# DLRM CIN tower: evacuation of each phase split in two, semaphores for the kept half and the stacked copy, new product-ring numbering and event placement

A Trainium2 kernel in raw Bass, reviewed for correctness before it was run.

## The reference

~~~python
import numpy as np
import jax
import jax.numpy as jnp
def _softmax(x, axis=-1):
    return jax.nn.softmax(x, axis=axis)
def _gelu(x):
    return jax.nn.gelu(x, approximate=True)
def _silu(x):
    return jax.nn.silu(x)
def _sigmoid(x):
    return jax.nn.sigmoid(x)
def _layernorm(x, axis=-1, eps=1e-05):
    m = jnp.mean(x, axis=axis, keepdims=True)
    v = jnp.var(x, axis=axis, keepdims=True)
    return (x - m) / jnp.sqrt(v + eps)
def _scatter_add(tgt, idx, src, axis=0):
    return tgt.at[idx].add(src)
def _segment_sum(src, seg, n):
    return jax.ops.segment_sum(src, seg, n)
kernel_name = 'mk_dlrm_tower_d1_rec_r8_6a2ced'
def setup_inputs(seed: int=0):
    np.random.seed(seed)
    _w = jnp.asarray
    def _rec_inputs():
        import jax
        import jax.numpy as jnp
        _tk = jax.random.key(seed)
        dense_ctx = jax.random.normal(jax.random.fold_in(_tk, 190), (2048, 16), jnp.float32)
        ids = jnp.stack([jax.random.randint(jax.random.fold_in(_tk, 200 + f), (2048,), 0, v, jnp.int32) for f, v in enumerate([125000, 125000, 1250, 12500, 125000, 12500, 12500, 125000, 1250, 125000, 125000, 1000, 12500, 12500, 1000, 1250, 125000, 125000, 12500, 1000, 1000, 12500, 12500, 125000, 1000, 12500, 1250, 1250, 1250, 125000, 1000, 1000, 125000, 125000, 12500, 125000, 12500, 12500, 1250])], axis=1)
        tbl_0 = 0.05 * jax.random.normal(jax.random.fold_in(_tk, 500 + 0), (125000, 16), jnp.float32)
        tbl_1 = 0.05 * jax.random.normal(jax.random.fold_in(_tk, 500 + 1), (125000, 16), jnp.float32)
        tbl_2 = 0.05 * jax.random.normal(jax.random.fold_in(_tk, 500 + 2), (1250, 16), jnp.float32)
        tbl_3 = 0.05 * jax.random.normal(jax.random.fold_in(_tk, 500 + 3), (12500, 16), jnp.float32)
        tbl_4 = 0.05 * jax.random.normal(jax.random.fold_in(_tk, 500 + 4), (125000, 16), jnp.float32)
        tbl_5 = 0.05 * jax.random.normal(jax.random.fold_in(_tk, 500 + 5), (12500, 16), jnp.float32)
        tbl_6 = 0.05 * jax.random.normal(jax.random.fold_in(_tk, 500 + 6), (12500, 16), jnp.float32)
        tbl_7 = 0.05 * jax.random.normal(jax.random.fold_in(_tk, 500 + 7), (125000, 16), jnp.float32)
        tbl_8 = 0.05 * jax.random.normal(jax.random.fold_in(_tk, 500 + 8), (1250, 16), jnp.float32)
        tbl_9 = 0.05 * jax.random.normal(jax.random.fold_in(_tk, 500 + 9), (125000, 16), jnp.float32)
        tbl_10 = 0.05 * jax.random.normal(jax.random.fold_in(_tk, 500 + 10), (125000, 16), jnp.float32)
        tbl_11 = 0.05 * jax.random.normal(jax.random.fold_in(_tk, 500 + 11), (1000, 16), jnp.float32)
        tbl_12 = 0.05 * jax.random.normal(jax.random.fold_in(_tk, 500 + 12), (12500, 16), jnp.float32)
        tbl_13 = 0.05 * jax.random.normal(jax.random.fold_in(_tk, 500 + 13), (12500, 16), jnp.float32)
        tbl_14 = 0.05 * jax.random.normal(jax.random.fold_in(_tk, 500 + 14), (1000, 16), jnp.float32)
        tbl_15 = 0.05 * jax.random.normal(jax.random.fold_in(_tk, 500 + 15), (1250, 16), jnp.float32)
        tbl_16 = 0.05 * jax.random.normal(jax.random.fold_in(_tk, 500 + 16), (125000, 16), jnp.float32)
        tbl_17 = 0.05 * jax.random.normal(jax.random.fold_in(_tk, 500 + 17), (125000, 16), jnp.float32)
        tbl_18 = 0.05 * jax.random.normal(jax.random.fold_in(_tk, 500 + 18), (12500, 16), jnp.float32)
        tbl_19 = 0.05 * jax.random.normal(jax.random.fold_in(_tk, 500 + 19), (1000, 16), jnp.float32)
        tbl_20 = 0.05 * jax.random.normal(jax.random.fold_in(_tk, 500 + 20), (1000, 16), jnp.float32)
        tbl_21 = 0.05 * jax.random.normal(jax.random.fold_in(_tk, 500 + 21), (12500, 16), jnp.float32)
        tbl_22 = 0.05 * jax.random.normal(jax.random.fold_in(_tk, 500 + 22), (12500, 16), jnp.float32)
        tbl_23 = 0.05 * jax.random.normal(jax.random.fold_in(_tk, 500 + 23), (125000, 16), jnp.float32)
        tbl_24 = 0.05 * jax.random.normal(jax.random.fold_in(_tk, 500 + 24), (1000, 16), jnp.float32)
        tbl_25 = 0.05 * jax.random.normal(jax.random.fold_in(_tk, 500 + 25), (12500, 16), jnp.float32)
        tbl_26 = 0.05 * jax.random.normal(jax.random.fold_in(_tk, 500 + 26), (1250, 16), jnp.float32)
        tbl_27 = 0.05 * jax.random.normal(jax.random.fold_in(_tk, 500 + 27), (1250, 16), jnp.float32)
        tbl_28 = 0.05 * jax.random.normal(jax.random.fold_in(_tk, 500 + 28), (1250, 16), jnp.float32)
        tbl_29 = 0.05 * jax.random.normal(jax.random.fold_in(_tk, 500 + 29), (125000, 16), jnp.float32)
        tbl_30 = 0.05 * jax.random.normal(jax.random.fold_in(_tk, 500 + 30), (1000, 16), jnp.float32)
        tbl_31 = 0.05 * jax.random.normal(jax.random.fold_in(_tk, 500 + 31), (1000, 16), jnp.float32)
        tbl_32 = 0.05 * jax.random.normal(jax.random.fold_in(_tk, 500 + 32), (125000, 16), jnp.float32)
        tbl_33 = 0.05 * jax.random.normal(jax.random.fold_in(_tk, 500 + 33), (125000, 16), jnp.float32)
        tbl_34 = 0.05 * jax.random.normal(jax.random.fold_in(_tk, 500 + 34), (12500, 16), jnp.float32)
        tbl_35 = 0.05 * jax.random.normal(jax.random.fold_in(_tk, 500 + 35), (125000, 16), jnp.float32)
        tbl_36 = 0.05 * jax.random.normal(jax.random.fold_in(_tk, 500 + 36), (12500, 16), jnp.float32)
        tbl_37 = 0.05 * jax.random.normal(jax.random.fold_in(_tk, 500 + 37), (12500, 16), jnp.float32)
        tbl_38 = 0.05 * jax.random.normal(jax.random.fold_in(_tk, 500 + 38), (1250, 16), jnp.float32)
        _rk = jax.random.fold_in(_tk, 7)
        W_top1 = 0.0606339 * jax.random.normal(jax.random.fold_in(_tk, 801), (272, 512), jnp.float32)
        W_top2 = 0.0441942 * jax.random.normal(jax.random.fold_in(_tk, 802), (512, 256), jnp.float32)
        W_top3 = 0.0625 * jax.random.normal(jax.random.fold_in(_tk, 803), (256, 1), jnp.float32)
        b_top1 = jnp.zeros((512,), jnp.float32)
        b_top2 = jnp.zeros((256,), jnp.float32)
        return (dense_ctx, ids, tbl_0, tbl_1, tbl_2, tbl_3, tbl_4, tbl_5, tbl_6, tbl_7, tbl_8, tbl_9, tbl_10, tbl_11, tbl_12, tbl_13, tbl_14, tbl_15, tbl_16, tbl_17, tbl_18, tbl_19, tbl_20, tbl_21, tbl_22, tbl_23, tbl_24, tbl_25, tbl_26, tbl_27, tbl_28, tbl_29, tbl_30, tbl_31, tbl_32, tbl_33, tbl_34, tbl_35, tbl_36, tbl_37, tbl_38, W_top1, b_top1, W_top2, b_top2, W_top3)
    dense_ctx, ids, tbl_0, tbl_1, tbl_2, tbl_3, tbl_4, tbl_5, tbl_6, tbl_7, tbl_8, tbl_9, tbl_10, tbl_11, tbl_12, tbl_13, tbl_14, tbl_15, tbl_16, tbl_17, tbl_18, tbl_19, tbl_20, tbl_21, tbl_22, tbl_23, tbl_24, tbl_25, tbl_26, tbl_27, tbl_28, tbl_29, tbl_30, tbl_31, tbl_32, tbl_33, tbl_34, tbl_35, tbl_36, tbl_37, tbl_38, W_top1, b_top1, W_top2, b_top2, W_top3 = _rec_inputs()
    def _L0_rec_setup():
        import jax, jax.numpy as jnp
        import numpy as np
        B, F0, D = (256, 39, 16)
        LAYER_SIZES = [128, 128, 128]
        key = jax.random.key(seed)
        ks = jax.random.split(key, 1 + 2 * len(LAYER_SIZES))
        inputs = jax.random.normal(ks[0], (B, F0, D), dtype=jnp.float32)
        out = {'inputs': inputs}
        field_nums = [F0]
        for i, size in enumerate(LAYER_SIZES):
            fk = field_nums[-1]
            fan_in = F0 * fk
            scale = np.sqrt(2.0 / (fan_in + size)).astype(np.float32)
            out[f'w{i}'] = jax.random.normal(ks[1 + 2 * i], (F0, fk, size), dtype=jnp.float32) * scale
            out[f'b{i}'] = jnp.zeros((size,), dtype=jnp.float32)
            field_nums.append(size // 2)
        return out
    _L0_rec_all = _L0_rec_setup()
    _L0_rec_in = {k: v for k, v in _L0_rec_all.items() if k in ('w0', 'w1', 'w2', 'b0', 'b1', 'b2')}
    del _L0_rec_all
    return {'dense_ctx': dense_ctx, 'ids': ids, 'tbl_0': tbl_0, 'tbl_1': tbl_1, 'tbl_2': tbl_2, 'tbl_3': tbl_3, 'tbl_4': tbl_4, 'tbl_5': tbl_5, 'tbl_6': tbl_6, 'tbl_7': tbl_7, 'tbl_8': tbl_8, 'tbl_9': tbl_9, 'tbl_10': tbl_10, 'tbl_11': tbl_11, 'tbl_12': tbl_12, 'tbl_13': tbl_13, 'tbl_14': tbl_14, 'tbl_15': tbl_15, 'tbl_16': tbl_16, 'tbl_17': tbl_17, 'tbl_18': tbl_18, 'tbl_19': tbl_19, 'tbl_20': tbl_20, 'tbl_21': tbl_21, 'tbl_22': tbl_22, 'tbl_23': tbl_23, 'tbl_24': tbl_24, 'tbl_25': tbl_25, 'tbl_26': tbl_26, 'tbl_27': tbl_27, 'tbl_28': tbl_28, 'tbl_29': tbl_29, 'tbl_30': tbl_30, 'tbl_31': tbl_31, 'tbl_32': tbl_32, 'tbl_33': tbl_33, 'tbl_34': tbl_34, 'tbl_35': tbl_35, 'tbl_36': tbl_36, 'tbl_37': tbl_37, 'tbl_38': tbl_38, 'W_top1': W_top1, 'b_top1': b_top1, 'W_top2': W_top2, 'b_top2': b_top2, 'W_top3': W_top3, 'L0_rec_w0': _L0_rec_in['w0'], 'L0_rec_w1': _L0_rec_in['w1'], 'L0_rec_w2': _L0_rec_in['w2'], 'L0_rec_b0': _L0_rec_in['b0'], 'L0_rec_b1': _L0_rec_in['b1'], 'L0_rec_b2': _L0_rec_in['b2']}
def reference(dense_ctx, ids, tbl_0, tbl_1, tbl_2, tbl_3, tbl_4, tbl_5, tbl_6, tbl_7, tbl_8, tbl_9, tbl_10, tbl_11, tbl_12, tbl_13, tbl_14, tbl_15, tbl_16, tbl_17, tbl_18, tbl_19, tbl_20, tbl_21, tbl_22, tbl_23, tbl_24, tbl_25, tbl_26, tbl_27, tbl_28, tbl_29, tbl_30, tbl_31, tbl_32, tbl_33, tbl_34, tbl_35, tbl_36, tbl_37, tbl_38, W_top1, b_top1, W_top2, b_top2, W_top3, L0_rec_w0, L0_rec_w1, L0_rec_w2, L0_rec_b0, L0_rec_b1, L0_rec_b2):
    import jax
    import jax.numpy as jnp
    def _L0_rec_ref(inputs, w0, w1, w2, b0, b1, b2):
        import jax, jax.numpy as jnp
        import numpy as np
        B, F0, D = (256, 39, 16)
        LAYER_SIZES = [128, 128, 128]
        x0 = inputs
        xk = inputs
        params = [(w0, b0), (w1, b1), (w2, b2)]
        n_layers = len(params)
        direct = []
        for idx, (W, b) in enumerate(params):
            z = jnp.einsum('bhd,bkd,hks->bsd', x0, xk, W) + b[None, :, None]
            z = jax.nn.relu(z)
            if idx != n_layers - 1:
                half = z.shape[1] // 2
                xk = z[:, :half, :]
                direct.append(z[:, half:, :])
            else:
                direct.append(z)
        logit = jnp.sum(jnp.concatenate(direct, axis=1), axis=-1)
        return logit
    e = jnp.stack([tbl_0[ids[:, 0]], tbl_1[ids[:, 1]], tbl_2[ids[:, 2]], tbl_3[ids[:, 3]], tbl_4[ids[:, 4]], tbl_5[ids[:, 5]], tbl_6[ids[:, 6]], tbl_7[ids[:, 7]], tbl_8[ids[:, 8]], tbl_9[ids[:, 9]], tbl_10[ids[:, 10]], tbl_11[ids[:, 11]], tbl_12[ids[:, 12]], tbl_13[ids[:, 13]], tbl_14[ids[:, 14]], tbl_15[ids[:, 15]], tbl_16[ids[:, 16]], tbl_17[ids[:, 17]], tbl_18[ids[:, 18]], tbl_19[ids[:, 19]], tbl_20[ids[:, 20]], tbl_21[ids[:, 21]], tbl_22[ids[:, 22]], tbl_23[ids[:, 23]], tbl_24[ids[:, 24]], tbl_25[ids[:, 25]], tbl_26[ids[:, 26]], tbl_27[ids[:, 27]], tbl_28[ids[:, 28]], tbl_29[ids[:, 29]], tbl_30[ids[:, 30]], tbl_31[ids[:, 31]], tbl_32[ids[:, 32]], tbl_33[ids[:, 33]], tbl_34[ids[:, 34]], tbl_35[ids[:, 35]], tbl_36[ids[:, 36]], tbl_37[ids[:, 37]], tbl_38[ids[:, 38]]], axis=1)
    z = _L0_rec_ref(e, L0_rec_w0, L0_rec_w1, L0_rec_w2, L0_rec_b0, L0_rec_b1, L0_rec_b2)
    z = z.reshape(z.shape[0], -1)
    h = jnp.concatenate([z, dense_ctx], axis=1)
    h = jnp.maximum(h @ W_top1 + b_top1, 0.0)
    h = jnp.maximum(h @ W_top2 + b_top2, 0.0)
    y = h @ W_top3
    return y
_drawn_inputs = setup_inputs
def setup_inputs(seed=0):
    import zlib
    import numpy as np
    out = dict(_drawn_inputs(seed))
    spreads = {'b_top1': (0.0, 2.0),
     'b_top2': (0.0, 2.0),
     'L0_rec_b0': (0.0, 0.35),
     'L0_rec_b1': (0.0, 0.532),
     'L0_rec_b2': (0.0, 0.8)}
    factors = {'tbl_0': 8.0,
     'tbl_1': 8.0,
     'tbl_2': 8.0,
     'tbl_3': 8.0,
     'tbl_4': 8.0,
     'tbl_5': 8.0,
     'tbl_6': 8.0,
     'tbl_7': 8.0,
     'tbl_8': 8.0,
     'tbl_9': 8.0,
     'tbl_10': 8.0,
     'tbl_11': 8.0,
     'tbl_12': 8.0,
     'tbl_13': 8.0,
     'tbl_14': 8.0,
     'tbl_15': 8.0,
     'tbl_16': 8.0,
     'tbl_17': 8.0,
     'tbl_18': 8.0,
     'tbl_19': 8.0,
     'tbl_20': 8.0,
     'tbl_21': 8.0,
     'tbl_22': 8.0,
     'tbl_23': 8.0,
     'tbl_24': 8.0,
     'tbl_25': 8.0,
     'tbl_26': 8.0,
     'tbl_27': 8.0,
     'tbl_28': 8.0,
     'tbl_29': 8.0,
     'tbl_30': 8.0,
     'tbl_31': 8.0,
     'tbl_32': 8.0,
     'tbl_33': 8.0,
     'tbl_34': 8.0,
     'tbl_35': 8.0,
     'tbl_36': 8.0,
     'tbl_37': 8.0,
     'tbl_38': 8.0,
     'L0_rec_w0': 8.0,
     'L0_rec_w1': 6.216,
     'L0_rec_w2': 4.698,
     'dense_ctx': 8.0}
    for name, (base, spread) in spreads.items():
        noise = np.random.default_rng([zlib.crc32(name.encode()), seed]).standard_normal(out[name].shape)
        drawn = base * np.exp(spread * noise) if base else spread * noise
        out[name] = jnp.asarray(drawn.astype(out[name].dtype))
    for name, factor in factors.items():
        out[name] = (out[name] * factor).astype(out[name].dtype)
    return out
~~~

## The kernel before

This version passed the check below.

~~~python
from contextlib import ExitStack
import numpy as np
import concourse.bass as bass
from concourse import mybir
FIELDS, DIM, BATCH = 39, 16, 2048
SIZE = 128
KEPT = SIZE // 2
ROWS = 128
BLOCKS = BATCH // ROWS
HALF = DIM // 2 * ROWS
BLOCK_COLS = DIM * ROWS
BANK = 512
SHIFTS = FIELDS // 2 + 1
SHORT_0, LAST_0 = 3, 6
FIRST_SHIFT = {0: 0, 1: 4, 2: 8, 4: 12, 5: 16}
SHORT_K = 10
CONTEXT, TOP1, TOP2 = 16, 512, 256
UNITS = {0: 7, 1: 20, 2: 20}
UNITS_0, UNITS_K = UNITS[0], UNITS[1]
GROUPS = [(0, 1), (2, 3), (4, 5), (6, 7), (8, 9), (10,), (11, 12), (13, 14), (15, 16), (17, 18), (19,)]
SPLIT = {0: (1, SHORT_0, 5), 1: (1, 4, 7, SHORT_K, 12, 14, 17), 2: (1, 4, 7, SHORT_K, 12, 14, 17)}
P_RING, PART_RING, PAIR_RING = 4, 2, 4
LAG = 1
EVAC_AT = 3
def rows_of(layer, t):
    if t == (SHORT_0 if layer == 0 else SHORT_K):
        return 32 if layer == 0 else 64
    return 128
def first_field(t):
    return 2 * t - (t > SHORT_K)
class Unit:
    def __init__(self, layer, t, phase, n, s):
        self.layer, self.t, self.phase, self.n = layer, t, phase, n
        self.rows = rows_of(layer, t)
        self.split = t in SPLIT[layer]
        self.s = s
class Section:
    def __init__(self, phases, last=False, first=False):
        self.phases, self.units, self.first = phases, [], first
        s = 0
        for ph, (layer, half) in enumerate(phases):
            for t in range(UNITS[layer]):
                self.units.append(Unit(layer, t, ph, len(self.units), s))
                s += self.units[-1].split
        self.splits = s
        self.n_shift = 0 if last else len(self.units)
        self.s_shift = 0 if last else s
        self.tail = [Unit(1, t, -1, t - UNITS_K, sum(x < t for x in SPLIT[1]) - len(SPLIT[1]))
                     for t in range(UNITS_K)]
    def at(self, phase, t):
        return next(u.n for u in self.units if u.phase == phase and u.t == t)
    def needs_last_phase(self, phase):
        if phase == 0:
            return False
        layer, half = self.phases[phase]
        return self.phases[phase - 1] == (layer - 1, half)
    def p_slot(self, u):
        return u.n % P_RING if u.n < 0 else (u.n - self.n_shift) % P_RING
    def part_slot(self, u):
        return u.s % PART_RING if u.n < 0 else (u.s - self.s_shift) % PART_RING
    def before(self, u, slot, chosen):
        known = ([] if self.first else self.tail) + self.units
        same = [x for x in known if x.n < u.n and chosen(x) and slot(x) == slot(u)]
        return same[-1] if same else None
A, B = 0, 1
FIRST = Section([(0, A), (1, A)], first=True)
LOOP = Section([(0, B), (2, A), (1, B), (0, A), (2, B), (1, A)])
LAST = Section([(0, B), (2, A), (1, B), (2, B)], last=True)
def counts_before(section, j):
    if section is FIRST:
        return 0, 0, 0
    return (j * len(LOOP.units) + len(FIRST.units), j * LOOP.splits + FIRST.splits,
            j * len(LOOP.phases) + len(FIRST.phases))
def halves_before(section, phase, j):
    if section is FIRST:
        return 0
    return j * 2 + (1 if section.phases[phase][1] == B else 2)
def build(nc, ids, tables, w0, w0_mirror, w12_whole, w12_split, bias0, bias1, bias2,
          top1, top1_context, top2, top3, top_bias1, top_bias2, context, eye, out):
    f32, f32r, i32, u32 = mybir.dt.float32, mybir.dt.float32r, mybir.dt.int32, mybir.dt.uint32
    ALU, ACT, AX = mybir.AluOpType, mybir.ActivationFunctionType, mybir.AxisListType
    whole_list = [(l, t) for l in UNITS for t in range(UNITS[l]) if t not in SPLIT[l]]
    split_list = [(l, t) for l in UNITS for t in range(UNITS[l]) if t in SPLIT[l]]
    whole_0 = sum(l == 0 for l, t in whole_list)
    split_0 = sum(l == 0 for l, t in split_list)
    out_rows = out.rearrange("(a b) c -> a (b c)", b=ROWS)
    x0_dram = nc.dram_tensor("x0_dram", [BLOCKS, 2 * FIELDS, BLOCK_COLS], f32)
    with ExitStack() as ctx:
        def sb(name, shape, dtype=f32):
            return ctx.enter_context(nc.sbuf_tensor(name, shape, dtype))
        def sem(name):
            return ctx.enter_context(nc.semaphore(name))
        x0_rep = sb("x0_rep", [128, UNITS_K, HALF])
        pair_rep = sb("pair_rep", [128, HALF])
        pair_shift = sb("pair_shift", [128, PAIR_RING, HALF])
        x1 = sb("x1", [128, HALF])
        x2 = sb("x2", [128, HALF])
        direct01 = sb("direct01", [128, HALF])
        direct2 = sb("direct2", [128, HALF])
        prod = sb("prod", [128, P_RING, HALF])
        prod_hi = sb("prod_hi", [128, PART_RING, HALF], f32r)
        prod_lo = sb("prod_lo", [128, PART_RING, HALF], f32r)
        w_whole = sb("w_whole", [128, len(whole_list), SIZE])
        w_hi = sb("w_hi", [128, len(split_list), SIZE], f32r)
        w_lo = sb("w_lo", [128, len(split_list), SIZE], f32r)
        ids_sb = sb("ids_sb", [ROWS, FIELDS], i32)
        emb = sb("emb", [ROWS, FIELDS * DIM])
        x0_sb = sb("x0_sb", [2 * FIELDS, HALF])
        sums = sb("sums", [128, 2, ROWS])
        part_sums = sb("part_sums", [128, 2, ROWS])
        context_sb = sb("context_sb", [CONTEXT, ROWS])
        top1_sb = sb("top1_sb", [128, 2, TOP1])
        top1c_sb = sb("top1c_sb", [CONTEXT, TOP1])
        top2_sb = sb("top2_sb", [128, TOP1 // 128, TOP2])
        top3_sb = sb("top3_sb", [128, TOP2 // 128])
        tb1_sb = sb("tb1_sb", [128, TOP1 // 128])
        tb2_sb = sb("tb2_sb", [128, TOP2 // 128])
        bias_sb = sb("bias_sb", [128, 3])
        h1 = sb("h1", [128, TOP1 // 128, ROWS])
        h2 = sb("h2", [128, TOP2 // 128, ROWS])
        y_sb = sb("y_sb", [1, ROWS])
        eye_sb = sb("eye_sb", [128, 128])
        acc = ctx.enter_context(nc.psum_tensor("acc", [128, 2, HALF], f32))
        turned = ctx.enter_context(nc.psum_tensor("turned", [128, 2, BANK], f32))
        top_a = ctx.enter_context(nc.psum_tensor("top_a", [128, TOP1 // 128, ROWS], f32))
        top_b = ctx.enter_context(nc.psum_tensor("top_b", [128, TOP1 // 128, ROWS], f32))
        raw = x0_rep[:, :, 0:SIZE]
        raw_direct = x0_rep[:, :, SIZE:2 * SIZE]
        raw_mirror = x0_rep[:, :, 2 * SIZE:3 * SIZE]
        SHORT_AT = slice(64, 96)
        pair_short = x0_rep[SHORT_AT, SHORT_K, :]
        consts_loaded = sem("consts_loaded")
        cin_weights_loaded = sem("cin_weights_loaded")
        pair_sums_ready = sem("pair_sums_ready")
        w_hi_ready = sem("w_hi_ready")
        weights_ready = sem("weights_ready")
        ids_loaded = sem("ids_loaded")
        gathered = sem("gathered")
        turned_ready = sem("turned_ready")
        turned_taken = sem("turned_taken")
        x0_stored = sem("x0_stored")
        pair_rep_loaded = sem("pair_rep_loaded")
        shift_loaded = [sem(f"shift_loaded{r}") for r in range(PAIR_RING)]
        pair_short_loaded = sem("pair_short_loaded")
        x0_rep_loaded = [sem(f"x0_rep_loaded{g}") for g in range(len(GROUPS))]
        prod_ready = sem("prod_ready")
        hi_ready = sem("hi_ready")
        lo_ready = sem("lo_ready")
        unit_done = sem("unit_done")
        phase_taken = sem("phase_taken")
        half_reduced = sem("half_reduced")
        sums_ready = sem("sums_ready")
        context_loaded = sem("context_loaded")
        top1_done, top2_done, top3_done = sem("top1_done"), sem("top2_done"), sem("top3_done")
        h1_ready, h2_ready, y_ready = sem("h1_ready"), sem("h2_ready"), sem("y_ready")
        y_stored = sem("y_stored")
        waited, gather_waited = sem("waited"), sem("gather_waited")
        N_CONSTS = 10
        N_CIN = 4
        TURNS = HALF // BANK
        block = ctx.enter_context(nc.Block())
        @block.sync
        def _(sp):
            for dst, src in ((raw_direct[:, 0:UNITS_0, :], w0), (raw_mirror[:, 0:UNITS_0, :], w0_mirror),
                             (w_whole[:, whole_0:, :], w12_whole),
                             (raw[:, split_0:len(split_list), :], w12_split)):
                sp.dma_start(dst, src).then_inc(cin_weights_loaded, 16)
            def pairs_from(j, half, field, outer, inner):
                base = x0_dram[bass.ds(j, 1), field:field + 1, half * HALF:(half + 1) * HALF]
                return bass.AP(base.tensor, base.offset, [[outer[0] * BLOCK_COLS, outer[1]],
                                                          [inner[0] * BLOCK_COLS, inner[1]], [1, HALF]])
            def load_pair_slot(j, half, item, before):
                if before is not None:
                    sp.wait_ge(prod_ready, before)
                    sp.sem_inc(waited, 1)
                slot = pair_shift[:, item % PAIR_RING, :]
                if item in FIRST_SHIFT:
                    src = pairs_from(j, half, FIRST_SHIFT[item], (1, 32), (1, 4))
                elif item == SHORT_0:
                    slot, src = pair_shift[SHORT_AT, item % PAIR_RING, :], pairs_from(j, half, 48, (1, 8), (1, 4))
                elif item == LAST_0:
                    src = pairs_from(j, half, 32, (1, 16), (1, 8))
                else:
                    src = pairs_from(j, half, 32, (0, 16), (1, 8))
                sp.dma_start(slot, src).then_inc(shift_loaded[item % PAIR_RING], 16)
            def load_x0_rep(j, half, g, before):
                if before is not None:
                    sp.wait_ge(prod_ready, before)
                    sp.sem_inc(waited, 1)
                t = GROUPS[g][0]
                for r in range(rows_of(1, t) // KEPT):
                    sp.dma_start(x0_rep[r * KEPT:(r + 1) * KEPT, t:t + len(GROUPS[g]), :],
                                 pairs_from(j, half, first_field(t) + r, (0, KEPT), (2, len(GROUPS[g])))
                                 ).then_inc(x0_rep_loaded[g], 16)
            def store_x0(j):
                sp.wait_ge(turned_taken, TURNS * (j + 1))
                sp.sem_inc(waited, 1)
                for copy in (0, 1):
                    to = x0_dram[bass.ds(j, 1), copy * FIELDS:(copy + 1) * FIELDS, :]
                    sp.dma_start(to.rearrange("a f (h n) -> (a f h) n", h=2), x0_sb[:]).then_inc(x0_stored, 16)
                sp.wait_ge(x0_stored, 32 * (j + 1))
                sp.sem_inc(waited, 1)
            def load_layer0(j, half, section, phase, section_j):
                units = counts_before(section, section_j)[0]
                at = section.at(phase, 0)
                before = None if section is FIRST else units + at - UNITS_K
                if before is not None:
                    sp.wait_ge(prod_ready, before)
                    sp.sem_inc(waited, 1)
                sp.dma_start(pair_rep[:], pairs_from(j, half, 0, (1, 32), (0, 4))).then_inc(pair_rep_loaded, 16)
                for item in range(3):
                    load_pair_slot(j, half, item, None)
                sp.dma_start(pair_short, pairs_from(j, half, 32, (1, 8), (0, 4))).then_inc(pair_short_loaded, 16)
                load_pair_slot(j, half, SHORT_0, None)
                for item in range(PAIR_RING, UNITS_0 + 1):
                    load_pair_slot(j, half, item, units + at + item - PAIR_RING + 1)
            for dst, src in ((eye_sb[:], eye), (bias_sb[:, 0:1], bias0), (bias_sb[:, 1:2], bias1),
                             (bias_sb[:, 2:3], bias2)):
                sp.dma_start(dst, src).then_inc(consts_loaded, 16)
            for dst, src in ((top1_sb[:], top1), (top1c_sb[:], top1_context), (top2_sb[:], top2),
                             (top3_sb[:], top3), (tb1_sb[:], top_bias1), (tb2_sb[:], top_bias2)):
                sp.dma_start(dst, src).then_inc(consts_loaded, 16)
            sp.dma_start(context_sb[:], context[0]).then_inc(context_loaded, 16)
            store_x0(0)
            sp.wait_ge(weights_ready, 1)
            load_layer0(0, A, FIRST, 0, None)
            for g in range(len(GROUPS)):
                load_x0_rep(0, A, g, None)
            def section_loads(j, section):
                units = counts_before(section, j)[0]
                load_layer0(j, B, section, 0, j)
                if section is LOOP:
                    store_x0(j + 1)
                for g, group in enumerate(GROUPS):
                    load_x0_rep(j, B, g, units + section.at(1, group[-1]) + 1)
                if section is LOOP:
                    load_layer0(j + 1, A, section, 3, j)
                    for g, group in enumerate(GROUPS):
                        load_x0_rep(j + 1, A, g, units + section.at(4, group[-1]) + 1)
                    sp.wait_ge(top1_done, j + 1)
                    sp.sem_inc(waited, 1)
                    sp.dma_start(context_sb[:], context[bass.ds(j + 1, 1)].rearrange("a p n -> (a p) n")
                                 ).then_inc(context_loaded, 16)
            with sp.Fori(0, BLOCKS - 1) as j:
                section_loads(j, LOOP)
            section_loads(BLOCKS - 1, LAST)
        @block.gpsimd
        def _(pool):
            def gather(j):
                pool.dma_start(ids_sb[:], ids[bass.ds(j * ROWS, ROWS), :]).then_inc(ids_loaded, 16)
                pool.wait_ge(ids_loaded, 16 * (j + 1))
                pool.sem_inc(gather_waited, 1)
                for f in range(FIELDS):
                    pool.indirect_dma_start(
                        out=emb[:, f * DIM:(f + 1) * DIM], out_offset=None, in_=tables[f],
                        in_offset=bass.IndirectOffsetOnAxis(ap=ids_sb[:, f:f + 1].bitcast(u32), axis=0),
                    ).then_inc(gathered, 16)
            gather(0)
            with pool.Fori(1, BLOCKS) as j:
                pool.wait_ge(gathered, 16 * FIELDS * j)
                pool.wait_ge(turned_ready, TURNS * j)
                gather(j)
        @block.vector
        def _(dve):
            dve.wait_ge(cin_weights_loaded, 16 * N_CIN)
            for t in range(UNITS_0):
                if (0, t) in whole_list:
                    to = w_whole[:, whole_list.index((0, t)), :]
                else:
                    to = raw[:, split_list.index((0, t)), :]
                nc.vector.tensor_tensor(to, raw_direct[:, t, :], raw_mirror[:, t, :],
                                        ALU.add).then_inc(pair_sums_ready, 1)
            dve.wait_ge(pair_sums_ready, UNITS_0)
            for k in range(len(split_list)):
                nc.vector.tensor_copy(w_hi[:, k, :], raw[:, k, :]).then_inc(w_hi_ready, 1)
            dve.wait_ge(w_hi_ready, len(split_list))
            for k, (l, t) in enumerate(split_list):
                at = SHORT_AT if (l, t) == (0, SHORT_0) else slice(0, rows_of(l, t))
                to = w_hi if (l, t) == (0, SHORT_0) else w_lo
                last = nc.vector.tensor_tensor(to[at, k, :], raw[at, k, :], w_hi[at, k, :].bitcast(f32),
                                               ALU.subtract)
            last.then_inc(weights_ready, 1)
            def low_part(section, u, units, splits):
                if (old := section.before(u, section.part_slot, lambda x: x.split)) is not None:
                    dve.wait_ge(unit_done, units + old.n + 1)
                dve.wait_ge(prod_ready, units + u.n + 1)
                dve.wait_ge(hi_ready, splits + u.s + 1)
                ring = section.part_slot(u)
                at, lo = slice(0, u.rows), prod_lo[:, ring, :]
                if u.rows == 64:
                    lo = prod_hi[64:128, ring, :]
                elif u.rows == 32:
                    at, lo = SHORT_AT, prod_hi[32:64, ring, :]
                nc.vector.tensor_tensor(lo, prod[at, section.p_slot(u), :], prod_hi[at, ring, :].bitcast(f32),
                                        ALU.subtract).then_inc(lo_ready, 1)
            def reduce_half(j, n, which, half, phase_no):
                src = (direct01, direct2)[which]
                dst = (sums, part_sums)[half]
                dve.wait_ge(phase_taken, phase_no)
                nc.vector.tensor_reduce(dst[:, which, :], src[:].rearrange("p (d b) -> p b d", b=ROWS),
                                        AX.X, ALU.add).then_inc(half_reduced, 1)
                if half == B:
                    dve.wait_ge(half_reduced, j * 4 + n)
                    nc.vector.tensor_tensor(sums[:, which, :], sums[:, which, :],
                                            part_sums[:, which, :], ALU.add).then_inc(sums_ready, 1)
            def section_products(j, section, events):
                units, splits, phases = counts_before(section, j)
                waiting = []
                for u in section.units:
                    if u.t == 0 and u.layer > 0:
                        half = section.phases[u.phase][1]
                        source = next((p for p in reversed(range(u.phase))
                                       if section.phases[p] == (u.layer - 1, half)), -1)
                        dve.wait_ge(phase_taken, phases + source + 1)
                    at = slice(0, u.rows)
                    if u.layer == 0:
                        no = halves_before(section, u.phase, j)
                        if u.t == 0:
                            dve.wait_ge(pair_rep_loaded, (no + 1) * 16)
                        items = (LAST_0, LAST_0 + 1) if u.t == LAST_0 else (u.t,)
                        for item in items:
                            dve.wait_ge(shift_loaded[item % PAIR_RING], (no * 2 + item // PAIR_RING + 1) * 16)
                        in0, in1 = pair_rep[:], pair_shift[:, u.t % PAIR_RING, :]
                        if u.t == SHORT_0:
                            dve.wait_ge(pair_short_loaded, (no + 1) * 16)
                            at = SHORT_AT
                            in0, in1 = pair_short, pair_shift[at, u.t % PAIR_RING, :]
                        elif u.t == LAST_0:
                            in0 = pair_shift[:, (LAST_0 + 1) % PAIR_RING, :]
                    else:
                        if u.layer == 1:
                            g = next(g for g, group in enumerate(GROUPS) if u.t in group)
                            if u.t == GROUPS[g][0]:
                                no = halves_before(section, u.phase, j)
                                dve.wait_ge(x0_rep_loaded[g], (no + 1) * (16 * (u.rows // KEPT)))
                        in0, in1 = (x1, x2)[u.layer - 1][at, :], x0_rep[at, u.t, :]
                    old = section.before(u, section.p_slot, lambda x: True)
                    if old is not None:
                        if old.split:
                            dve.wait_ge(lo_ready, splits + old.s + 1)
                        else:
                            dve.wait_ge(unit_done, units + old.n + 1)
                    nc.vector.tensor_tensor(prod[at, section.p_slot(u), :], in0, in1,
                                            ALU.mult).then_inc(prod_ready, 1)
                    if u.split:
                        waiting.append(u)
                    if waiting and waiting[0].n == u.n - LAG:
                        low_part(section, waiting.pop(0), units, splits)
                    for args in events.get((u.phase, u.t), ()):
                        reduce_half(*args)
                assert not waiting
            section_products(None, FIRST, {})
            def loop_events(j, section):
                phases = counts_before(section, j)[2]
                ev = {(0, 5): [(j, 1, 0, A, phases)],
                      (2, 6): [(j, 2, 1, A, phases + 2)],
                      (3, 5): [(j, 3, 0, B, phases + 3)]}
                if section is LOOP:
                    ev[(5, 6)] = [(j, 4, 1, B, phases + 5)]
                return ev
            with dve.Fori(0, BLOCKS - 1) as j:
                section_products(j, LOOP, loop_events(j, LOOP))
            j = BLOCKS - 1
            section_products(j, LAST, loop_events(j, LAST))
            reduce_half(j, 4, 1, B, counts_before(LAST, j)[2] + 4)
        @block.scalar
        def _(act):
            def take_turned(j, g):
                n = j * TURNS + g
                act.wait_ge(turned_ready, n + 1)
                nc.scalar.copy(x0_sb[:, g * BANK:(g + 1) * BANK],
                               turned[0:2 * FIELDS, g, :]).then_inc(turned_taken, 1)
            def take_phase(section, ph, units):
                layer = section.phases[ph][0] if ph >= 0 else 1
                end = section.at(ph, UNITS[layer] - 1) + 1 if ph >= 0 else 0
                slot = ph % 2
                act.wait_ge(unit_done, units + end)
                z, b = acc[:, slot, :], bias_sb[:, layer:layer + 1]
                relu = ACT.Relu
                if layer == 0:
                    nc.scalar.activation(x1[0:KEPT, :], z[0:KEPT, :], relu, bias=b[0:KEPT, :])
                    nc.scalar.activation(x1[KEPT:128, :], z[0:KEPT, :], relu, bias=b[0:KEPT, :])
                    nc.scalar.activation(direct01[KEPT:128, :], z[KEPT:128, :], relu,
                                                bias=b[KEPT:128, :]).then_inc(phase_taken, 1)
                if layer == 1:
                    nc.scalar.activation(x2[0:KEPT, :], z[KEPT:128, :], relu, bias=b[KEPT:128, :])
                    nc.scalar.activation(x2[KEPT:128, :], z[KEPT:128, :], relu, bias=b[KEPT:128, :])
                    nc.scalar.activation(direct01[0:KEPT, :], z[0:KEPT, :], relu,
                                                bias=b[0:KEPT, :]).then_inc(phase_taken, 1)
                if layer == 2:
                    nc.scalar.activation(direct2[:], z, relu, bias=b).then_inc(phase_taken, 1)
            def top_relu1(j):
                act.wait_ge(top1_done, j + 1)
                for m in range(TOP1 // 128):
                    last = nc.scalar.activation(h1[:, m, :], top_a[:, m, :], ACT.Relu, bias=tb1_sb[:, m:m + 1])
                last.then_inc(h1_ready, 1)
            def top_relu2(j):
                act.wait_ge(top2_done, j + 1)
                for m in range(TOP2 // 128):
                    last = nc.scalar.activation(h2[:, m, :], top_b[:, m, :], ACT.Relu, bias=tb2_sb[:, m:m + 1])
                last.then_inc(h2_ready, 1)
            def store_y(j):
                act.wait_ge(top3_done, j + 1)
                nc.scalar.copy(y_sb[:], top_b[0:1, TOP2 // 128, :]).then_inc(y_ready, 1)
                act.wait_ge(y_ready, j + 1)
                act.dma_start(out_rows[bass.ds(j, 1), :], y_sb[:]).then_inc(y_stored, 16)
            def section_scalar(j, section, events):
                units, splits, phases = counts_before(section, j)
                for u in section.units:
                    if u.t == 0 and section.needs_last_phase(u.phase):
                        take_phase(section, u.phase - 1, units)
                    if u.split:
                        if (old := section.before(u, section.part_slot, lambda x: x.split)) is not None:
                            act.wait_ge(unit_done, units + old.n + 1)
                        act.wait_ge(prod_ready, units + u.n + 1)
                        hi, p = prod_hi[:, section.part_slot(u), :], prod[:, section.p_slot(u), :]
                        at = slice(0, u.rows)
                        if u.rows == 32:
                            nc.scalar.copy(hi[0:32, :], p[SHORT_AT, :])
                            at = SHORT_AT
                        nc.scalar.copy(hi[at, :], p[at, :]).then_inc(hi_ready, 1)
                    if u.t == EVAC_AT and not section.needs_last_phase(u.phase) and not (
                            section is FIRST and u.phase == 0):
                        take_phase(section, u.phase - 1, units)
                    for step in events.get((u.phase, u.t), ()):
                        step()
            act.wait_ge(consts_loaded, 16 * N_CONSTS)
            for g in range(TURNS):
                take_turned(0, g)
            section_scalar(None, FIRST, {})
            with act.Fori(0, BLOCKS - 1) as j:
                act.wait_ge(x0_stored, 32 * (j + 1))
                ev = {(0, g + 2): [lambda g=g: take_turned(j + 1, g)] for g in range(TURNS)}
                ev[(5, 11)] = [lambda: top_relu1(j)]
                ev[(5, 14)] = [lambda: top_relu2(j)]
                ev[(5, 17)] = [lambda: store_y(j)]
                section_scalar(j, LOOP, ev)
                act.wait_ge(y_stored, 16 * (j + 1))
            j = BLOCKS - 1
            section_scalar(j, LAST, {})
            take_phase(LAST, 3, counts_before(LAST, j)[0])
            top_relu1(j)
            top_relu2(j)
            store_y(j)
            act.wait_ge(y_stored, 16 * BLOCKS)
        @block.tensor
        def _(pe):
            emb_by_dim = emb[:].rearrange("p (r q) -> p q r", q=DIM // 2)
            def turn(j, g, first=False):
                if g == 0:
                    pe.wait_ge(gathered, (j + 1) * (16 * FIELDS))
                if not first:
                    pe.wait_ge(turned_taken, j * TURNS + (g - 1))
                for q in range(4):
                    last = nc.tensor.transpose(turned[0:2 * FIELDS, g, q * ROWS:(q + 1) * ROWS],
                                               emb_by_dim[:, 4 * g + q, :], eye_sb[:])
                last.then_inc(turned_ready, 1)
            def top_layer1(j):
                pe.wait_ge(sums_ready, 2 * (j + 1))
                pe.wait_ge(context_loaded, 16 * (j + 1))
                for m in range(TOP1 // 128):
                    cols = slice(m * 128, (m + 1) * 128)
                    nc.tensor.matmul(top_a[:, m, :], top1_sb[:, 0, cols], sums[:, 0, :], start=True, stop=False)
                    nc.tensor.matmul(top_a[:, m, :], top1_sb[:, 1, cols], sums[:, 1, :], start=False, stop=False)
                    last = nc.tensor.matmul(top_a[:, m, :], top1c_sb[:, cols], context_sb[:],
                                            start=False, stop=True)
                last.then_inc(top1_done, 1)
            def top_layer2(j):
                pe.wait_ge(h1_ready, j + 1)
                for m in range(TOP2 // 128):
                    for k in range(TOP1 // 128):
                        last = nc.tensor.matmul(top_b[:, m, :], top2_sb[:, k, m * 128:(m + 1) * 128],
                                                h1[:, k, :], start=k == 0, stop=k == TOP1 // 128 - 1)
                last.then_inc(top2_done, 1)
            def top_layer3(j):
                pe.wait_ge(h2_ready, j + 1)
                for k in range(TOP2 // 128):
                    last = nc.tensor.matmul(top_b[0:1, TOP2 // 128, :], top3_sb[:, k:k + 1], h2[:, k, :],
                                            start=k == 0, stop=k == TOP2 // 128 - 1)
                last.then_inc(top3_done, 1)
            def section_matmuls(j, section, events):
                units, splits, phases = counts_before(section, j)
                for u in section.units:
                    if u.t == 0 and not (section is FIRST):
                        pe.wait_ge(phase_taken, phases + (u.phase - 1))
                    first, last_unit = u.t == 0, u.t == UNITS[u.layer] - 1
                    slot = u.phase % 2
                    if u.split:
                        k = split_list.index((u.layer, u.t))
                        pe.wait_ge(lo_ready, splits + u.s + 1)
                        steps = {128: [(w_hi, prod_hi, 128), (w_hi, prod_lo, 128), (w_lo, prod_hi, 128)],
                                 64: [(w_hi, prod_hi, 128), (w_lo, prod_hi, 64)],
                                 32: [(w_hi, prod_hi, 96)]}[u.rows]
                        ring = section.part_slot(u)
                    else:
                        k = whole_list.index((u.layer, u.t))
                        pe.wait_ge(prod_ready, units + u.n + 1)
                        steps = [(w_whole, prod, 128)]
                        ring = section.p_slot(u)
                    for i, (w, p, rows) in enumerate(steps):
                        for c in range(HALF // BANK):
                            cols = slice(c * BANK, (c + 1) * BANK)
                            last = nc.tensor.matmul(acc[:, slot, cols], w[0:rows, k, :], p[0:rows, ring, cols],
                                                    start=first and i == 0,
                                                    stop=last_unit and i == len(steps) - 1)
                    last.then_inc(unit_done, 1)
                    for step in events.get((u.phase, u.t), ()):
                        step()
            pe.wait_ge(consts_loaded, 16 * N_CONSTS)
            for g in range(TURNS):
                turn(0, g, first=True)
            pe.wait_ge(weights_ready, 1)
            section_matmuls(None, FIRST, {})
            with pe.Fori(0, BLOCKS - 1) as j:
                ev = {(0, g + 1): [lambda g=g: turn(j + 1, g)] for g in range(TURNS)}
                ev[(5, 9)] = [lambda: top_layer1(j)]
                ev[(5, 13)] = [lambda: top_layer2(j)]
                ev[(5, 16)] = [lambda: top_layer3(j)]
                section_matmuls(j, LOOP, ev)
            j = BLOCKS - 1
            section_matmuls(j, LAST, {})
            top_layer1(j)
            top_layer2(j)
            top_layer3(j)
def pair_indices():
    none = FIELDS * FIELDS
    one = np.full((128, UNITS_0), none)
    other = one.copy()
    def put(row, t, i, shift):
        k = (i + shift) % FIELDS
        if i < FIELDS:
            one[row, t] = FIELDS * i + k
            if shift > 0:
                other[row, t] = FIELDS * k + i
    for t, first in FIRST_SHIFT.items():
        for row in range(128):
            put(row, t, row // 4, first + row % 4)
    for row in range(128):
        put(row, LAST_0, 32 + row % 8, row // 8)
    for row in range(96):
        put(row, SHORT_0, 32 + row % 32 // 4, 16 + row % 4)
    return one, other
def unit_weights(w, t):
    rows = w[first_field(t) * KEPT:first_field(t) * KEPT + rows_of(1, t)]
    return np.concatenate([rows, rows]) if t == SHORT_K else rows
def kernel(**inputs):
    import concourse.bacc as bacc
    from concourse.bass_utils import run_bass_kernel_spmd
    a = {name: np.asarray(value) for name, value in inputs.items()}
    one, other = pair_indices()
    flat0 = np.concatenate([a["L0_rec_w0"].reshape(FIELDS * FIELDS, SIZE), np.zeros((1, SIZE), np.float32)])
    w1 = a["L0_rec_w1"].reshape(FIELDS * KEPT, SIZE)
    w12 = {1: np.concatenate([w1[:, KEPT:], w1[:, :KEPT]], axis=1),
           2: a["L0_rec_w2"].reshape(FIELDS * KEPT, SIZE)}
    b1 = a["L0_rec_b1"]
    top1 = a["W_top1"]
    arrays = {
        "ids": a["ids"],
        **{f"tbl_{f}": a[f"tbl_{f}"] for f in range(FIELDS)},
        "w0": flat0[one],
        "w0_mirror": flat0[other],
        "w12_whole": np.stack([unit_weights(w12[l], t) for l in (1, 2) for t in range(UNITS_K)
                               if t not in SPLIT[l]], axis=1),
        "w12_split": np.stack([unit_weights(w12[l], t) for l in (1, 2) for t in range(UNITS_K)
                               if t in SPLIT[l]], axis=1),
        "bias0": a["L0_rec_b0"].reshape(SIZE, 1),
        "bias1": np.concatenate([b1[KEPT:], b1[:KEPT]]).reshape(SIZE, 1),
        "bias2": a["L0_rec_b2"].reshape(SIZE, 1),
        "top1": np.stack([np.concatenate([top1[KEPT:2 * KEPT], top1[:KEPT]]),
                          top1[2 * KEPT:4 * KEPT]], axis=1),
        "top1_context": top1[4 * KEPT:],
        "top2": a["W_top2"].reshape(TOP1 // 128, 128, TOP2).transpose(1, 0, 2),
        "top3": a["W_top3"].reshape(TOP2 // 128, 128).T,
        "top_bias1": a["b_top1"].reshape(TOP1 // 128, 128).T,
        "top_bias2": a["b_top2"].reshape(TOP2 // 128, 128).T,
        "context": a["dense_ctx"].reshape(BLOCKS, ROWS, CONTEXT).transpose(0, 2, 1),
        "eye": np.eye(128, dtype=np.float32),
    }
    arrays = {name: np.ascontiguousarray(x) for name, x in arrays.items()}
    nc = bacc.Bacc("TRN2", target_bir_lowering=False, num_devices=1)
    aps = {name: nc.dram_tensor(name, x.shape, mybir.dt.from_np(x.dtype), kind="ExternalInput").ap()
           for name, x in arrays.items()}
    out = nc.dram_tensor("y", (BATCH, 1), mybir.dt.float32, kind="ExternalOutput").ap()
    tables = [aps.pop(f"tbl_{f}") for f in range(FIELDS)]
    build(nc, aps.pop("ids"), tables, **aps, out=out)
    result = run_bass_kernel_spmd(nc, [arrays], core_ids=[0])
    return result.results[0]["y"]
~~~

## The change

The change shortens the waits between engines in the pipelined CIN loop. Evacuating a phase becomes `take_kept`, which feeds the next layer's products under its own semaphore `x_taken`, and `take_results`, which fills the direct sums and frees the accumulator. The 32-row split unit releases VectorE after its first ScalarE copy, and TensorE waits for the second copy through `stack_ready`. The product ring starts every section at slot 0 by skipping slots inside a section, and the transposes, reductions and top-layer steps move to other units.

~~~diff
--- before.py
+++ after.py
@@ -20,9 +20,9 @@
 GROUPS = [(0, 1), (2, 3), (4, 5), (6, 7), (8, 9), (10,), (11, 12), (13, 14), (15, 16), (17, 18), (19,)]
 SPLIT = {0: (1, SHORT_0, 5), 1: (1, 4, 7, SHORT_K, 12, 14, 17), 2: (1, 4, 7, SHORT_K, 12, 14, 17)}
 P_RING, PART_RING, PAIR_RING = 4, 2, 4
 LAG = 1
-EVAC_AT = 3
+KEPT_AT, RESULTS_AT = 3, 4
 def rows_of(layer, t):
     if t == (SHORT_0 if layer == 0 else SHORT_K):
         return 32 if layer == 0 else 64
     return 128
@@ -42,9 +42,10 @@
             for t in range(UNITS[layer]):
                 self.units.append(Unit(layer, t, ph, len(self.units), s))
                 s += self.units[-1].split
         self.splits = s
-        self.n_shift = 0 if last else len(self.units)
+        passed = 0 if last else -len(self.units) % P_RING
+        self.passed_at = [len(self.units) * (i + 1) // (passed + 1) for i in range(passed)]
         self.s_shift = 0 if last else s
         self.tail = [Unit(1, t, -1, t - UNITS_K, sum(x < t for x in SPLIT[1]) - len(SPLIT[1]))
                      for t in range(UNITS_K)]
     def at(self, phase, t):
@@ -54,9 +55,9 @@
             return False
         layer, half = self.phases[phase]
         return self.phases[phase - 1] == (layer - 1, half)
     def p_slot(self, u):
-        return u.n % P_RING if u.n < 0 else (u.n - self.n_shift) % P_RING
+        return (u.n + sum(u.n >= x for x in self.passed_at)) % P_RING
     def part_slot(self, u):
         return u.s % PART_RING if u.n < 0 else (u.s - self.s_shift) % PART_RING
     def before(self, u, slot, chosen):
         known = ([] if self.first else self.tail) + self.units
@@ -74,8 +75,10 @@
 def halves_before(section, phase, j):
     if section is FIRST:
         return 0
     return j * 2 + (1 if section.phases[phase][1] == B else 2)
+def kept_before(section, j):
+    return 0 if section is FIRST else j * sum(layer < 2 for layer, _ in LOOP.phases) + len(FIRST.phases)
 def build(nc, ids, tables, w0, w0_mirror, w12_whole, w12_split, bias0, bias1, bias2,
           top1, top1_context, top2, top3, top_bias1, top_bias2, context, eye, out):
     f32, f32r, i32, u32 = mybir.dt.float32, mybir.dt.float32r, mybir.dt.int32, mybir.dt.uint32
     ALU, ACT, AX = mybir.AluOpType, mybir.ActivationFunctionType, mybir.AxisListType
@@ -150,8 +153,10 @@
         phase_taken = sem("phase_taken")
         half_reduced = sem("half_reduced")
         sums_ready = sem("sums_ready")
         context_loaded = sem("context_loaded")
+        x_taken = sem("x_taken")
+        stack_ready = sem("stack_ready")
         top1_done, top2_done, top3_done = sem("top1_done"), sem("top2_done"), sem("top3_done")
         h1_ready, h2_ready, y_ready = sem("h1_ready"), sem("h2_ready"), sem("y_ready")
         y_stored = sem("y_stored")
         waited, gather_waited = sem("waited"), sem("gather_waited")
@@ -310,9 +315,10 @@
                     if u.t == 0 and u.layer > 0:
                         half = section.phases[u.phase][1]
                         source = next((p for p in reversed(range(u.phase))
                                        if section.phases[p] == (u.layer - 1, half)), -1)
-                        dve.wait_ge(phase_taken, phases + source + 1)
+                        kept = sum(section.phases[p][0] < 2 for p in range(source + 1))
+                        dve.wait_ge(x_taken, kept_before(section, j) + kept)
                     at = slice(0, u.rows)
                     if u.layer == 0:
                         no = halves_before(section, u.phase, j)
                         if u.t == 0:
@@ -351,11 +357,11 @@
                 assert not waiting
             section_products(None, FIRST, {})
             def loop_events(j, section):
                 phases = counts_before(section, j)[2]
-                ev = {(0, 5): [(j, 1, 0, A, phases)],
+                ev = {(0, 6): [(j, 1, 0, A, phases)],
                       (2, 6): [(j, 2, 1, A, phases + 2)],
-                      (3, 5): [(j, 3, 0, B, phases + 3)]}
+                      (3, 6): [(j, 3, 0, B, phases + 3)]}
                 if section is LOOP:
                     ev[(5, 6)] = [(j, 4, 1, B, phases + 5)]
                 return ev
             with dve.Fori(0, BLOCKS - 1) as j:
@@ -369,27 +375,28 @@
                 n = j * TURNS + g
                 act.wait_ge(turned_ready, n + 1)
                 nc.scalar.copy(x0_sb[:, g * BANK:(g + 1) * BANK],
                                turned[0:2 * FIELDS, g, :]).then_inc(turned_taken, 1)
-            def take_phase(section, ph, units):
+            def last_phase(section, ph):
                 layer = section.phases[ph][0] if ph >= 0 else 1
+                return layer, acc[:, ph % 2, :], bias_sb[:, layer:layer + 1]
+            def take_kept(section, ph, units):
+                layer, z, b = last_phase(section, ph)
                 end = section.at(ph, UNITS[layer] - 1) + 1 if ph >= 0 else 0
-                slot = ph % 2
                 act.wait_ge(unit_done, units + end)
-                z, b = acc[:, slot, :], bias_sb[:, layer:layer + 1]
-                relu = ACT.Relu
-                if layer == 0:
-                    nc.scalar.activation(x1[0:KEPT, :], z[0:KEPT, :], relu, bias=b[0:KEPT, :])
-                    nc.scalar.activation(x1[KEPT:128, :], z[0:KEPT, :], relu, bias=b[0:KEPT, :])
-                    nc.scalar.activation(direct01[KEPT:128, :], z[KEPT:128, :], relu,
-                                                bias=b[KEPT:128, :]).then_inc(phase_taken, 1)
-                if layer == 1:
-                    nc.scalar.activation(x2[0:KEPT, :], z[KEPT:128, :], relu, bias=b[KEPT:128, :])
-                    nc.scalar.activation(x2[KEPT:128, :], z[KEPT:128, :], relu, bias=b[KEPT:128, :])
-                    nc.scalar.activation(direct01[0:KEPT, :], z[0:KEPT, :], relu,
-                                                bias=b[0:KEPT, :]).then_inc(phase_taken, 1)
-                if layer == 2:
-                    nc.scalar.activation(direct2[:], z, relu, bias=b).then_inc(phase_taken, 1)
+                if layer < 2:
+                    x, kept = ((x1, slice(0, KEPT)), (x2, slice(KEPT, 128)))[layer]
+                    nc.scalar.activation(x[0:KEPT, :], z[kept, :], ACT.Relu, bias=b[kept, :])
+                    nc.scalar.activation(x[KEPT:128, :], z[kept, :], ACT.Relu,
+                                         bias=b[kept, :]).then_inc(x_taken, 1)
+            def take_results(section, ph, j):
+                layer, z, b = last_phase(section, ph)
+                if layer == 0 and section is not FIRST:
+                    n = 1 if section.phases[ph][1] == B else 3
+                    act.wait_ge(half_reduced, j * 4 + n)
+                at = (slice(KEPT, 128), slice(0, KEPT), slice(0, 128))[layer]
+                to = direct2 if layer == 2 else direct01
+                nc.scalar.activation(to[at, :], z[at, :], ACT.Relu, bias=b[at, :]).then_inc(phase_taken, 1)
             def top_relu1(j):
                 act.wait_ge(top1_done, j + 1)
                 for m in range(TOP1 // 128):
                     last = nc.scalar.activation(h1[:, m, :], top_a[:, m, :], ACT.Relu, bias=tb1_sb[:, m:m + 1])
@@ -407,39 +414,42 @@
             def section_scalar(j, section, events):
                 units, splits, phases = counts_before(section, j)
                 for u in section.units:
                     if u.t == 0 and section.needs_last_phase(u.phase):
-                        take_phase(section, u.phase - 1, units)
+                        take_kept(section, u.phase - 1, units)
+                        take_results(section, u.phase - 1, j)
                     if u.split:
                         if (old := section.before(u, section.part_slot, lambda x: x.split)) is not None:
                             act.wait_ge(unit_done, units + old.n + 1)
                         act.wait_ge(prod_ready, units + u.n + 1)
                         hi, p = prod_hi[:, section.part_slot(u), :], prod[:, section.p_slot(u), :]
-                        at = slice(0, u.rows)
+                        at = SHORT_AT if u.rows == 32 else slice(0, u.rows)
+                        nc.scalar.copy(hi[at, :], p[at, :]).then_inc(hi_ready, 1)
                         if u.rows == 32:
-                            nc.scalar.copy(hi[0:32, :], p[SHORT_AT, :])
-                            at = SHORT_AT
-                        nc.scalar.copy(hi[at, :], p[at, :]).then_inc(hi_ready, 1)
-                    if u.t == EVAC_AT and not section.needs_last_phase(u.phase) and not (
-                            section is FIRST and u.phase == 0):
-                        take_phase(section, u.phase - 1, units)
+                            nc.scalar.copy(hi[0:32, :], p[at, :]).then_inc(stack_ready, 1)
+                    if not section.needs_last_phase(u.phase) and not (section is FIRST and u.phase == 0):
+                        if u.t == KEPT_AT:
+                            take_kept(section, u.phase - 1, units)
+                        if u.t == RESULTS_AT:
+                            take_results(section, u.phase - 1, j)
                     for step in events.get((u.phase, u.t), ()):
                         step()
             act.wait_ge(consts_loaded, 16 * N_CONSTS)
             for g in range(TURNS):
                 take_turned(0, g)
             section_scalar(None, FIRST, {})
             with act.Fori(0, BLOCKS - 1) as j:
                 act.wait_ge(x0_stored, 32 * (j + 1))
-                ev = {(0, g + 2): [lambda g=g: take_turned(j + 1, g)] for g in range(TURNS)}
-                ev[(5, 11)] = [lambda: top_relu1(j)]
+                ev = {(0, 5 + g): [lambda g=g: take_turned(j + 1, g)] for g in range(TURNS)}
+                ev[(5, 10)] = [lambda: top_relu1(j)]
                 ev[(5, 14)] = [lambda: top_relu2(j)]
                 ev[(5, 17)] = [lambda: store_y(j)]
                 section_scalar(j, LOOP, ev)
                 act.wait_ge(y_stored, 16 * (j + 1))
             j = BLOCKS - 1
             section_scalar(j, LAST, {})
-            take_phase(LAST, 3, counts_before(LAST, j)[0])
+            take_kept(LAST, 3, counts_before(LAST, j)[0])
+            take_results(LAST, 3, j)
             top_relu1(j)
             top_relu2(j)
             store_y(j)
             act.wait_ge(y_stored, 16 * BLOCKS)
@@ -487,8 +497,10 @@
                     slot = u.phase % 2
                     if u.split:
                         k = split_list.index((u.layer, u.t))
                         pe.wait_ge(lo_ready, splits + u.s + 1)
+                        if u.rows == 32:
+                            pe.wait_ge(stack_ready, halves_before(section, u.phase, j) + 1)
                         steps = {128: [(w_hi, prod_hi, 128), (w_hi, prod_lo, 128), (w_lo, prod_hi, 128)],
                                  64: [(w_hi, prod_hi, 128), (w_lo, prod_hi, 64)],
                                  32: [(w_hi, prod_hi, 96)]}[u.rows]
                         ring = section.part_slot(u)
@@ -511,12 +523,12 @@
                 turn(0, g, first=True)
             pe.wait_ge(weights_ready, 1)
             section_matmuls(None, FIRST, {})
             with pe.Fori(0, BLOCKS - 1) as j:
-                ev = {(0, g + 1): [lambda g=g: turn(j + 1, g)] for g in range(TURNS)}
-                ev[(5, 9)] = [lambda: top_layer1(j)]
-                ev[(5, 13)] = [lambda: top_layer2(j)]
-                ev[(5, 16)] = [lambda: top_layer3(j)]
+                ev = {(0, g): [lambda g=g: turn(j + 1, g)] for g in range(TURNS)}
+                ev[(5, 5)] = [lambda: top_layer1(j)]
+                ev[(5, 9)] = [lambda: top_layer2(j)]
+                ev[(5, 13)] = [lambda: top_layer3(j)]
                 section_matmuls(j, LOOP, ev)
             j = BLOCKS - 1
             section_matmuls(j, LAST, {})
             top_layer1(j)
~~~

## The check

The check is the build for the chip, then a run in the instruction-level simulator with its race detector on. The run must end, and the outputs must be finite and agree with the reference within bounds. The ways it can end:

A. it passes
B. a data race: two accesses to the same memory (SBUF, PSUM or DRAM) that nothing orders, a PSUM bank conflict among them
C. a semaphore race: a wait that different increments can meet, or an increment or clear that is not ordered with a wait and can change what the wait sees
D. deadlock or hang: instructions wait on each other for ever, whether the build finds the cycle, the simulator stops, or the run times out
E. NaN or inf turns up in an output or on the way
F. wrong values: finite, but they differ from the reference by more than the check allows
G. a read of memory that was never written or still holds another tile's data, or an access out of bounds
H. the build refuses the kernel: no space, an operand or instruction that the hardware rules do not allow, or a check of the builder such as low-precision accumulation
I. the chip stops the program with an error

## The review, before the run

**Least trusted: `prod` after the 32-row unit.** `hi_ready` now fires before the second copy, `nc.scalar.copy(hi[0:32, :], p[at, :])`. VectorE's reuse of that slot waits only on `lo_ready`, which no longer covers this read of `prod[64:96]`. Each place where the slot comes round has to be checked.
- FIRST: n=3 and n=7 share slot 3. Unit 7 is (1,0) and waits `x_taken >= 1`. That follows `unit_done >= 7`, and TensorE reached it only after `stack_ready >= 1`.
- LOOP phase 0 and LAST: n=3 and n=7 share slot 3. Unit 7 waits for `kept_before` = 4j+2. ScalarE gives that increment in `take_kept(-1)` at t=3, after the stack copy in program order.
- LOOP phase 3: n=50 and n=54 share slot 3 (51 and 55 mod 4). Unit 54 waits for 4j+4, given at phase 3 t=3, again after the copy.

All three are ordered. The old code already relied on a later ScalarE instruction's increment covering an earlier copy.

**`prod_hi`.** ScalarE writes partitions 0:32 while VectorE reads 64:96 and writes 32:64, so the ranges are disjoint. TensorE reads 0:96 after both `lo_ready` and `stack_ready`. The `stack_ready` waits are 1, then 2j+2 and 2j+3, and 32 in LAST, matching one increment per layer-0 phase. Reuse waits on `unit_done`.

**Ring numbering.** FIRST has 27 units and skips once, at 13. LOOP has 94 and skips at 31 and 62. Both end on slot 3, so the last four units hold slots 0..3, as the negative tail assumes. Near a skip the reuse distance drops to 3, as in 31 after 28 or 64 after 61. `before` searches the real slots. With `LAG = 1` the low part of a split unit is already issued at distance 3, so VectorE does not wait on itself.

**`x_taken`.** There is one increment per phase of layer below 2: one in FIRST, four per trip, three in LAST, 64 in all. The LOOP waits are 4j+2, 4j+3, 4j+4 and 4j+5; LAST waits for 62, 63 and 64. Overwriting `x1` or `x2` follows a `unit_done` that covers every earlier reader.

**`direct01` and `direct2`.** The reductions moved to (0,6) and (3,6), after that phase's last product, so `unit_done` no longer protects `direct01`. The new `act.wait_ge(half_reduced, j * 4 + n)` with n of 1 or 3 does. Layer-1 writes come later in ScalarE's order than those waits. `direct2` is still covered by later `unit_done` waits.

**PSUM.** `phase_taken` is raised by `take_results`, after both reads of `acc`, and TensorE waits for it before reusing the slot two phases later. `turned`, `top_a` and `top_b` occupy separate banks. The same-bank collision described in the Trainium skill's "PSUM — Partial Sum Buffer" therefore does not arise between these tensors.

**Deadlock.**
- TensorE stops after (5,5) for `sums_ready`. VectorE reaches (5,6) needing only unit (5,2), and ScalarE's results at (5,4) need nothing later.
- TensorE stops after (5,9) for `h1_ready`. ScalarE reaches (5,10) needing product (5,10), which needs unit (5,6), and split reuse of (5,4).
- TensorE stops after (5,13) for `h2_ready`. ScalarE's (5,14) needs the low part and unit of (5,10), both available.
- `take_results` at (1,4) and (4,4) waits for reductions at (0,6) and (3,6), whose `phase_taken` comes from (0,4) and (3,4).
- The transposes at (0,0) and (0,1) need only the previous trip's `turned_taken` and the gather.
- `store_x0` follows the layer-0 loads in SP's order, so the later `take_turned` closes no loop.

**Values and build.** Slices and biases in the two new functions match the old `take_phase`. Layer 2 keeps its `unit_done` wait in `take_kept`. No SBUF is added, only two semaphores, and no operand takes a new form.

Chances: A 88%, B 5%, C 1%, D 3%, E 0.5%, F 1%, G 0.5%, H 1%, I 0%.

Forecast: A

## The result

The version passed the check.

## Why

The verdict is given: the version passes. The run does not say which line orders which pair, so what follows is read from the code.

**Second copy of the 32-row unit.** `hi_ready` now fires after the first copy, and the stack copy `nc.scalar.copy(hi[0:32, :], p[at, :]).then_inc(stack_ready, 1)` follows it.
- Its write to `prod_hi[0:32]` is ordered before TensorE's 96-row read only by `pe.wait_ge(stack_ready, halves_before(section, u.phase, j) + 1)`. The counts agree: 1 in FIRST, 2j+2 and 2j+3 per trip, 32 in LAST. Without this wait the matmul would have only `lo_ready`, which does not wait for the stack copy (not run).
- Its read of `prod[64:96]` must end before the slot is written again. The pairs are units 3 and 7 (FIRST, LOOP phase 0, LAST) and 50 and 54 (LOOP phase 3). `lo_ready` does not cover that read.
- At least two waits do cover it. One is the `x_taken` wait before unit 7 or 54, because `take_kept` comes later in ScalarE's order. Another is `low_part` of unit (0,5), issued after product (0,6). It waits for that unit's `hi_ready`, which ScalarE also gives after the stack copy.

**`x_taken`.** The increment sits on the second activation, so both halves of `x1` or `x2` are written. There are 1 + 15·4 + 3 = 64 increments, and the largest wait is 64. On the first activation, the increment would let VectorE read partitions 64:128 early where a phase follows its source directly, in FIRST's (1, A) and LAST's (2, B) (not run); elsewhere VectorE has by then waited for the `hi_ready` of a later split unit.

**Accumulator.** `phase_taken` moved into `take_results`, the last reader of the slot. TensorE's `pe.wait_ge(phase_taken, phases + (u.phase - 1))` therefore still covers both reads. Had it been raised in `take_kept`, VectorE's reductions of `direct2` at (2,6) and (5,6) could start before `take_results` had written it (not run). TensorE's reuse of the slot would still come behind split units whose `hi_ready` ScalarE gives after `take_results`.

**`direct01`.** The reductions moved from (0,5) and (3,5) to (0,6) and (3,6), behind the phase's last product, so `unit_done` no longer implies them. `act.wait_ge(half_reduced, j * 4 + n)` states the order directly, with n=1 for phase 0 and n=3 for phase 3. It cannot close a loop, since those reductions themselves wait only for `phase_taken` from (0,4) and (3,4), and VectorE's work before them needs nothing that ScalarE gives after the new wait. ScalarE has also already waited for `prod_ready` of the split units at t=1 and t=4, which VectorE issues after the reduction. The new wait thus looks like a second guard.

**Ring numbering.** FIRST has 27 units and one skip at 13. LOOP has 94 and skips at 31 and 62. Each ends on slot 3, so the negative tail maps correctly under `(u.n + ...) % P_RING`. Next to a skip the reuse distance is 3. With `LAG = 1`, the low part of unit 28 is issued after product 29, before product 31 waits for it. With a lag of 3, and `assert not waiting` aside, VectorE would wait for its own later instruction (not run).

**Top layers.** TensorE stops after (5,5), (5,9) and (5,13). VectorE's (5,6) needs unit (5,2). ScalarE's (5,10) needs units (5,6) and (5,4). Its (5,14) needs the low part and unit of (5,10). All of these precede the stop that waits on them.

The evidence does not settle which guards are needed, since no run with one removed is shown. It also gives no timing, so whether the change shortens any wait is open.

## On a chip

The simulator pass leaves open whether the copies that carry no increment of their own for a given reader (such as the stack copy's read of `prod`) are finished on silicon when a later ScalarE instruction's increment is seen. The Trainium skill, "PSUM — Partial Sum Buffer", calls the ScalarE and VectorE queues strict FIFO, but no run on a chip is shown. How far the split `f32r` products agree with the reference on hardware is likewise shown by nothing above.

## The review in hindsight

The review was right. The deciding step was to treat the early `hi_ready` as a lost guard on `prod[64:96]`, list each place where the slot comes round (3 and 7, 50 and 54), and find an ordered path for each. Its counts for `x_taken`, `stack_ready` and the ring skips hold.

At least two guards went unmentioned. For the `prod` read it named the `x_taken` wait (and in FIRST the `unit_done` chain) but not a nearer one: `low_part` of unit (0,5) waits for a `hi_ready` that ScalarE gives after the stack copy, and VectorE runs it before unit 7 or 54. For `direct01` it credited only the new `half_reduced` wait, though ScalarE's `prod_ready` waits at t=1 and t=4 already come behind the reduction. Neither changes the verdict. They show that both places have more margin than the review states.

## What to carry to other kernels

When an increment moves to an earlier instruction, list every access that the old increment covered, reads as well as writes, and find the wait that now orders each, at every reader and at every slot reuse. When an event moves past the last product of a phase, check whether the counters that used to imply it still do. When a ring gets skipped slots, count the shortest reuse distance against the lag of any work that the same engine issues late.
